# A change to a kernel

A Trainium2 kernel in raw Bass. Each change is traced through the code before it is run; then its result is given, and at the end why.

## The inputs

The reference program's inputs, by name, type and shape:

~~~text
L0_attn_a_x: float32 [8, 512, 128]
L0_attn_a_W_in: float32 [128, 256]
L0_attn_a_b_in: float32 [256]
L0_attn_a_W_gate: float32 [128, 256]
L0_attn_a_b_gate: float32 [256]
L0_attn_a_conv_w: float32 [256, 1, 4]
L0_attn_a_conv_b: float32 [256]
L0_attn_a_A_log: float32 [256, 16]
L0_attn_a_D_skip: float32 [256]
L0_attn_a_W_delta: float32 [256, 256]
L0_attn_a_b_delta: float32 [256]
L0_attn_a_W_B: float32 [256, 16]
L0_attn_a_W_C: float32 [256, 16]
L0_attn_a_W_out: float32 [256, 128]
L0_attn_a_b_out: float32 [128]
L0_attn_b_w_qkv: float32 [128, 384]
L0_attn_b_b_qkv: float32 [384]
L0_attn_b_w_out: float32 [128, 128]
L0_attn_b_b_out: float32 [128]
L0_ffn_wg: float32 [8, 128]
L0_ffn_bg: float32 [8]
L0_ffn_Wgate: float32 [8, 512, 128]
L0_ffn_Wup: float32 [8, 512, 128]
L0_ffn_Wdown: float32 [8, 128, 512]
~~~

## The kernel

This version passes the check below. Parts that the changes do not touch are left out, as marked.

~~~python
import concourse.bass as bass
from concourse import mybir
# ... lines 3 to 9 stand in the diff
    ACT = mybir.ActivationFunctionType
    AX = mybir.AxisListType
    if stages is None:
        stages = ("ssm", "moe", "att", "moe")
    B, L, D = x.shape
    P = 128
    T = B * L // P
    TB = L // P
    DI = w_in.shape[1]
    J = DI // P
    NS = w_b.shape[1]
    KC = conv_w.shape[2]
    PAD = KC - 1
    E = router_w.shape[0]
# ... lines 24 to 29 stand in the diff
    G = 4
    R = NH // G
    STRIDE, WINDOW = 32, 64
    KS_N = L // STRIDE
# ... lines 34 to 37 left out
    TR = len(TERMS_Q) * DH
    ctx = ExitStack()
    with ctx:
        def sb(name, shape, dt=fp32):
            return ctx.enter_context(nc.sbuf_tensor(name, shape, dt))
        def sem(name):
            return ctx.enter_context(nc.semaphore(name))
        ts, ds = bass.ts, bass.ds
        bank = [ctx.enter_context(nc.psum_tensor(f"bank{i}", [P, 512], fp32)) for i in range(2)]
        score = [ctx.enter_context(nc.psum_tensor(f"score{i}", [P, 4, BAND], fp32)) for i in range(2)]
        bank += [score[i // 2][:, 2 * (i % 2):2 * (i % 2) + 2, :].rearrange("p a b -> p (a b)") for i in range(4)]
        bank += [ctx.enter_context(nc.psum_tensor(f"bank{i}", [P, 512], fp32)) for i in range(6, 8)]
        X = sb("X", [P, T, D])
        xnT = sb("xnT", [P, T * P])
        ident = sb("ident", [P, P])
        ones_row = sb("ones_row", [1, P])
        stats = sb("stats", [P, T, 6])
        mv = sb("mv", [P, T, 2])
# ... lines 56 to 62 stand in the diff
        rb_sb = sb("rb_sb", [P, E])
        wg_sb = sb("wg_sb", [P, E, HID])
        wu_sb = sb("wu_sb", [P, E, HID])
        wd_sb = sb("wd_sb", [P, E, HC, D])
        scr = ExitStack()
        def tmp(name, shape, dt=fp32):
            return scr.enter_context(nc.sbuf_tensor(name, shape, dt))
# ... lines 70 to 105 left out
        bank_b, bank_c = bank[0], bank[1]
        bank_da = [bank[2], bank[3]]
        bank_y = [bank[4], bank[5]]
# ... lines 109 to 123 stand in the diff
        wqkv_sb = tmp("wqkv_sb", [P, 3 * D])
        wo_sb = tmp("wo_sb", [P, G, D])
        bo_row = tmp("bo_row", [1, D])
# ... lines 127 to 149 left out
        scr.close()
        band_q = consts_b[:, 0:BAND]
# ... lines 152 to 157 stand in the diff
        s_lnst = sem("s_lnst")
        s_var = sem("s_var")
        s_std = sem("s_std")
        s_rstd = sem("s_rstd")
        s_xn = sem("s_xn")
        s_xt = sem("s_xt")
        s_xnT = sem("s_xnT")
# ... lines 165 to 186 left out
        s_op = sem("s_op")
        s_res = sem("s_res")
# ... lines 189 to 202 stand in the diff
        a_wo = sem("a_wo")
        a_xt = sem("a_xt")
# ... lines 205 to 229 left out
        a_rd = sem("a_rd")
        a_on = sem("a_on")
# ... lines 232 to 239 stand in the diff
            for c in range(4):
                sp.dma_start(X[:, ts(c, T // 4), :], xv[:, ts(c, T // 4), :]).then_inc(s_x[c], 16)
            nc_allow = ctx.enter_context(nc.allow_non_contiguous_dma(reason="small per-channel vectors"))
            if "ssm" in stages:
# ... lines 244 to 259 left out
                for dst, src in loads:
                    sp.dma_start(dst, src).then_inc(s_w, 16)
            if "moe" in stages:
                for dst, src in [
                    (rw_sb[:, :], router_w.rearrange("e d -> d e")),
                    (rb_sb[:, :], router_b.rearrange("(a e) -> a e", a=1).to_broadcast([P, E])),
# ... lines 266 to 276 stand in the diff
                         (bqk_sb[:, :], b_qkv[0:2 * D].rearrange("(c p) -> p c", p=P)),
                         (bv_all[:, :, :], bv.rearrange("(a h d) -> a h d", a=1, h=NH).to_broadcast([P, NH, DH])),
                         (consts_f[:, :], att_consts)]
# ... lines 280 to 282 left out
                for dst, src in loads:
                    sp.dma_start(dst, src).then_inc(a_w, 16)
                sp.wait_ge(a_cst, 1)
# ... lines 286 to 300 left out
                def stack_max(b, p):
                    sp.wait_ge(a_mp, 2 * b + 2)
                    for z in range(2):
                        for t in range(3):
                            at = 64 * z + TR + t
                            sp.dma_start(qs[at:at + 1, p, :, :], m_p[ts(z, NH // 2), t, :]).then_inc(a_ml[p], 16)
# ... lines 307 to 309 left out
                with sp.Fori(0, (B - 2) // 2) as i:
# ... lines 311 to 320 stand in the diff
                sp.wait_ge(a_res, B)
            ov = out.rearrange("b (t p) d -> p (b t) d", p=P)
            for c in range(4):
                sp.dma_start(ov[:, ts(c, T // 4), :], X[:, ts(c, T // 4), :]).then_inc(s_out, 16)
            sp.wait_ge(s_out, 64)
        @block.gpsimd
        def _(pool):
# ... lines 328 to 335 stand in the diff
            nc.gpsimd.affine_select(out=ident[:, :], in_=ident[:, :], compare_op=ALU.not_equal, fill=1.0,
                                    base=0, pattern=[[-1, P]], channel_multiplier=1).then_inc(s_cst, 1)
            for k in range(3):
                if k:
                    pool.wait_ge(s_cst, 3 + k)
                nc.gpsimd.affine_select(out=pick[:, :, :], in_=pick[:, :, :], compare_op=ALU.not_equal,
                                        fill=1.0, base=-2 * NS * k, pattern=[[-1, 2 * NS], [0, P]],
                                        channel_multiplier=1).then_inc(s_cst, 1)
            pool.wait_ge(s_cst, 6)
# ... lines 345 to 373 left out
            if "ssm" in stages:
# ... lines 375 to 378 left out
                with pool.Fori(0, (B - 2) // 2) as i:
# ... lines 380 to 390 stand in the diff
                nc.gpsimd.memset(ks[:, :, :, :], 1.0).then_inc(a_cst, 1)
# ... lines 392 to 410 left out
                def att_split_max(b, p):
# ... lines 412 to 415 left out
                    nc.gpsimd.tensor_tensor(m_p[:, 2, :], m_r[:, :], m_p[:, 1, :], ALU.subtract).then_inc(a_mp, 1)
# ... lines 417 to 421 left out
                att_next(1, 1)
# ... lines 423 to 440 stand in the diff
                if k in (0, 2):
                    nc.scalar.activation(xz[:, p, k // 2, PAD:], ps[:, :], ACT.Identity,
                                         bias=b_in_sb[:, k // 2:k // 2 + 1]).then_inc(s_unita, 1)
                elif k in (1, 3):
                    if k == 1 and not (isinstance(b, int) and b == 0):
                        act.wait_ge(s_silu, b)
                    nc.scalar.activation(lin[:, k // 2, :], ps[:, :], ACT.Identity,
                                         bias=b_gate_sb[:, k // 2:k // 2 + 1]).then_inc(s_unita, 1)
                elif k in (4, 5):
                    nc.scalar.activation(lin[:, J + k - 4, :], ps[:, :], ACT.Identity,
                                         bias=conv_b_sb[:, k - 4:k - 3]).then_inc(s_unita, 1)
# ... lines 452 to 486 left out
            def ssm_batch(b, p, first, last):
# ... lines 488 to 490 left out
                for n in range(NS):
# ... lines 492 to 500 left out
                    elif not last:
# ... lines 502 to 507 stand in the diff
                    act.wait_ge(a_st, 16 * b)
                nc.scalar.activation(qk_p[:, :, 0, :], qk_f[:, :, :], ACT.Copy).then_inc(a_sa, 1)
                act.wait_ge(a_sp, 2 * b + 1)
                nc.scalar.activation(qk_p[:, :, 1, :], qk_r[:, :, :], ACT.Copy).then_inc(a_sa, 1)
            def att_split_max(b, p, k):
# ... lines 513 to 515 left out
                nc.scalar.activation(m_f[:, :], bank[0][0:NH, :], ACT.Copy).then_inc(a_ma, 1)
# ... lines 517 to 542 left out
            for k, stage in enumerate(stages):
                layer_norm(k)
                if stage == "ssm":
                    act.wait_ge(s_w, 16 * 18)
                    nc.scalar.activation(a_exp[:, :, :], a_log_sb[:, :, :], ACT.Exp).then_inc(s_aneg, 1)
# ... lines 548 to 553 left out
                    with act.Fori(0, (B - 2) // 2) as i:
                        ssm_batch(2 * i + 1, 1, False, False)
# ... lines 556 to 576 stand in the diff
                    att_split(1, 1)
                    att_exps(0, 0)
                    att_split_max(1, 1, 0)
                    with act.Fori(0, (B - 2) // 2) as i:
# ... lines 581 to 587 left out
        def _(pe):
# ... lines 589 to 602 stand in the diff
                        pe.wait_ge(s_unita, 9 * b - 1)
                elif k == 1:
                    if not (isinstance(b, int) and b == 0):
                        pe.wait_ge(s_unita, 9 * b)
                elif k == 7:
                    if not (isinstance(b, int) and b < 2):
                        pe.wait_ge(s_res, b - 1)
# ... lines 610 to 660 left out
            def ssm_batch(b, p, first, last):
# ... lines 662 to 664 left out
                for n in range(NS):
# ... lines 666 to 678 left out
                    if not first and n == 5:
                        ssm_out(b - 1, 1 - p, False)
# ... lines 681 to 686 stand in the diff
                    if isinstance(b, int) and b == 1:
                        pe.wait_ge(a_ma, 1)
                    else:
                        pe.wait_ge(a_res, b - 1)
                    pe.wait_ge(a_ms, 2 * b)
                for c in range(2):
                    mm = nc.tensor.matmul(bank[c][:, :], wqkv_sb[:, ts(c, D)], xt[:, p, :], start=True, stop=True)
                mm.then_inc(a_qk, 1)
# ... lines 695 to 743 left out
            def att_heads(b, p, k, last):
                TM = TR + 3
# ... lines 746 to 829 left out
            for k, stage in enumerate(stages):
                layer_norm(k)
                if stage == "ssm":
# ... lines 833 to 835 left out
                    pe.wait_ge(s_cst, 6)
# ... lines 837 to 839 left out
                    with pe.Fori(0, (B - 2) // 2) as i:
                        ssm_batch(2 * i + 1, 1, False, False)
# ... lines 842 to 885 stand in the diff
                    pe.wait_ge(a_cst, 10)
                    pe.wait_ge(s_cst, 7)
# ... lines 888 to 897 left out
        @block.vector
# ... lines 899 to 934 stand in the diff
                    dve.wait_ge(s_da, 2 * NS * (b - 1))
                vec.scalar_tensor_tensor(out=dt[:, p, :, :], in0=pre_dt[:, :, :], scalar=0.0, in1=soft[:, :, :],
                                         op0=ALU.max, op1=ALU.add).then_inc(s_dt, 1)
# ... lines 938 to 960 left out
            def ssm_batch(b, p, first, last):
# ... lines 962 to 982 left out
                if last:
# ... lines 984 to 1002 stand in the diff
                then(vec.tensor_reduce(top[:, 4, :], lrank[:, :, :], AX.X, ALU.max))
                then(vec.tensor_tensor(one1[:, :, :], fallb, big(top[:, 4, :]), ALU.is_equal))
# ... lines 1005 to 1027 stand in the diff
                    dve.wait_ge(a_sp, 2 * b)
                vec.tensor_scalar(qk_f[:, 0, :], bank[0][:, :], bqk_sb[:, 0:1], DH ** -0.5, ALU.add, ALU.mult)
                vec.tensor_scalar(qk_f[:, 1, :], bank[1][:, :], bqk_sb[:, 1:2], None, ALU.add).then_inc(a_qf, 1)
# ... lines 1031 to 1079 left out
            for k, stage in enumerate(stages):
                layer_norm(k)
                if stage == "ssm":
                    dve.wait_ge(s_w, 16 * 18)
                    dve.wait_ge(s_cst, 3)
                    for j in range(J):
                        for t in range(KC):
                            vec.tensor_scalar(conv_diag[:, j, t, :], ident[:, :], conv_w_sb[:, j, t:t + 1], None,
                                              ALU.mult).then_inc(s_diag, 1)
# ... lines 1089 to 1091 left out
                    with dve.Fori(0, (B - 2) // 2) as i:
                        ssm_batch(2 * i + 1, 1, False, False)
# ... lines 1094 to 1129 stand in the diff
                    att_inputs(0, 0)
                    att_maxima(0)
                    att_step(0, 0)
                    with dve.Fori(0, (B - 2) // 2) as i:
# ... lines 1134 to 1143 left out
def kernel(**inputs):
# ... lines 1145 to 1149 left out
    arrays, args = {}, []
    for name in _INS:
# ... lines 1152 to 1158 left out
        args.append(nc.dram_tensor(f"in_{name}_dram", a.shape, _mybir.dt.from_np(a.dtype), kind="ExternalInput").ap())
# ... lines 1160 to 1163 left out
    neg = lambda seen: _np.where(seen, 0.0, -1.0e30)
    spread = (p == 32 * (_np.arange(128)[None, :] // 32) + 8) * 1.0
# ... lines 1166 to 1171 stand in the diff
    r = _run(nc, [arrays], core_ids=[0])
    return r.results[0]["out_0_dram"]
~~~

## The check

Each version is built for the chip and then run in the instruction-level simulator with its race detector on. The run must end, and the outputs must be finite and agree with the reference within bounds. A version can fail by a data race, a semaphore race, a deadlock, NaN or inf, wrong values, a read of memory that it has not written, or a refusal by the build. The simulator fills memory that was never written with NaN and refuses most reads of bytes that still belong to an earlier tile.

## Change 1, to the kernel above

~~~diff
--- before.py
+++ after.py
@@ -3,7 +3,7 @@
 from contextlib import ExitStack
 def hybrid_layer_kernel(nc, x, w_in, b_in, w_gate, b_gate, conv_w, conv_b, a_log, d_skip, w_delta,
                         b_delta, w_b, w_c, ssm_w_out, ssm_b_out, w_qkv, b_qkv, att_w_out, att_b_out,
-                        router_w, router_b, ffn_gate, ffn_up, ffn_down, att_consts, out, stages=None):
+                        router_w, router_b, ffn_gate, ffn_up, ffn_down, att_consts, moe_consts, out, stages=None):
     fp32 = mybir.dt.float32
     bf16 = mybir.dt.bfloat16
     ALU = mybir.AluOpType
@@ -24,6 +24,10 @@
     HID = ffn_gate.shape[2]
     HC = HID // P
     EPS = 1e-5
+    TH = T // 2
+    NB = (2 * P * TH + E * (P - 1)) // P
+    ROUTE_STEPS = 28
+    OF_PARITY = ((NB + 1) // 2, NB // 2)
     AHEAD = 4
     NH = 16
     DH = D // NH
@@ -56,7 +60,7 @@
         std = sb("std", [P, T])
         rstd = sb("rstd", [P, T])
         eps_col = sb("eps_col", [P, 1])
-        fall = sb("fall", [P, E])
+        zeros = sb("zeros", [P, D])
         xn = sb("xn", [P, 2, TB, D])
         identb = sb("identb", [P, P], bf16)
         rw_sb = sb("rw_sb", [P, E])
@@ -109,15 +113,41 @@
         bank_pre = [bank[6], bank[7]]
         scr.close()
         scr = ExitStack()
-        logits = tmp("logits", [P, T, E])
-        lrank = tmp("lrank", [P, T, E])
-        rest = tmp("rest", [P, T, E])
-        one1 = tmp("one1", [P, T, E])
-        one2 = tmp("one2", [P, T, E])
-        wts = tmp("wts", [P, T, E])
-        top = tmp("top", [P, 8, T])
-        sg = tmp("sg", [P, 2, L])
-        ht = tmp("ht", [P, 2, HC, L])
+        xna = tmp("xna", [P, T, D])
+        logits = tmp("logits", [P, TH, E])
+        lrank = tmp("lrank", [P, TH, E])
+        rest = tmp("rest", [P, TH, E])
+        one1 = tmp("one1", [P, TH, E])
+        one2 = tmp("one2", [P, TH, E])
+        both = tmp("both", [P, TH, E])
+        top = tmp("top", [P, 6, TH])
+        pick_w = tmp("pick_w", [P, 2, 2, TH])
+        tot = tmp("tot", [P, E, TH])
+        upto = tmp("upto", [P, E, TH])
+        over = tmp("over", [P, E, TH])
+        n_blocks = tmp("n_blocks", [P, E])
+        ends = tmp("ends", [P, E])
+        starts = tmp("starts", [P, E])
+        place = tmp("place", [P, E, TH])
+        placed = tmp("placed", [P, 2, TH, E])
+        row_f = tmp("row_f", [P, 2, TH])
+        row = tmp("row", [P, 2, 2, TH], mybir.dt.uint32)
+        ended = tmp("ended", [1, NB, E])
+        expert_f = tmp("expert_f", [1, NB])
+        expert = tmp("expert", [1, 2, NB], mybir.dt.int32)
+        mc = tmp("mc", [P, 2 * P + E * TH + TH + NB + E + E])
+        xg = tmp("xg", [P, 2, D])
+        xgT = tmp("xgT", [P, 2, P])
+        sg = tmp("sg", [P, 2, HID])
+        hid = tmp("hid", [P, 2, HID])
+        hidT = tmp("hidT", [P, 2, HC, P])
+        y_sb = tmp("y_sb", [P, 2, D])
+        yg = tmp("yg", [P, 2, 2, TH, D])
+        mc_parts, at = [], 0
+        for n in (P, P, E * TH, TH, NB, E, E):
+            mc_parts.append(mc[:, at:at + n])
+            at += n
+        before, ones_sq, keep, thresholds, counting, fall, ones_e = mc_parts
         scr.close()
         scr = ExitStack()
         xt = tmp("xt", [P, 2, L])
@@ -152,6 +182,8 @@
         band_k = consts_b[:, BAND:2 * BAND]
         far_k = consts_b[:, 2 * BAND:]
         den_pick = consts_f[:, 2 * BAND + L:]
+        sorted_x = [nc.dram_tensor(f"sorted_x{c}", (NB * P, D), fp32).ap() for c in range(2)]
+        sorted_y = [nc.dram_tensor(f"sorted_y{c}", (NB * P, D), fp32).ap() for c in range(2)]
         qk_dram = nc.dram_tensor("qk_parts", (2, 2, 3, P, L), bf16).ap()
         s_x = [sem(f"s_x{c}") for c in range(4)]
         s_cst = sem("s_cst")
@@ -189,14 +221,30 @@
         s_wf = sem("s_wf")
         s_lg = sem("s_lg")
         s_rt = sem("s_rt")
-        s_re2 = sem("s_re2")
+        s_df = sem("s_df")
         s_re = sem("s_re")
+        s_both = sem("s_both")
+        s_pr = sem("s_pr")
+        s_row = sem("s_row")
+        s_mc = sem("s_mc")
+        s_z = sem("s_z")
+        s_xna = sem("s_xna")
+        s_sc = sem("s_sc")
+        s_xl = [sem(f"s_xl{p}") for p in range(2)]
+        s_tx = sem("s_tx")
+        s_xgT = sem("s_xgT")
         s_g = sem("s_g")
+        s_sg = sem("s_sg")
         s_up = sem("s_up")
-        s_sg = sem("s_sg")
+        s_hd = sem("s_hd")
+        s_th = sem("s_th")
         s_ht = sem("s_ht")
         s_dn = sem("s_dn")
-        s_mx = sem("s_mx")
+        s_yb = sem("s_yb")
+        s_ys = [sem(f"s_ys{p}") for p in range(2)]
+        s_yg = [sem(f"s_yg{g}") for g in range(TB)]
+        s_a1 = sem("s_a1")
+        s_ad = sem("s_ad")
         s_out = sem("s_out")
         a_w = sem("a_w")
         a_cst = sem("a_cst")
@@ -232,8 +280,6 @@
         a_op = sem("a_op")
         a_res = sem("a_res")
         block = ctx.enter_context(nc.Block())
-        n_ln = len(stages)
-        ssm_loads = 0
         @block.sync
         def _(sp):
             xv = x.rearrange("b (t p) d -> p (b t) d", p=P)
@@ -266,11 +312,41 @@
                     (wg_sb[:, :, :], ffn_gate), (wu_sb[:, :, :], ffn_up), (wd_sb[:, :, :, :], ffn_down),
                 ]:
                     sp.dma_start(dst, src).then_inc(s_wf, 16)
-            if "att" in stages:
-                if "ssm" in stages:
+                sp.wait_ge(s_cst, 3)
+                for c in range(2):
+                    sp.dma_start(sorted_x[c].rearrange("(n p) d -> p n d", p=P),
+                                 zeros[:, None, :].to_broadcast([P, NB, D])).then_inc(s_z, 16)
+            def moe_blocks(m, c):
+                q = 2 * m + c
+                sp.wait_ge(s_sc, 16 * 2 * TH * (q + 1))
+                def load(j, p):
+                    if not (isinstance(j, int) and j < 2):
+                        sp.wait_ge(s_tx, q * NB + j - 1)
+                    sp.dma_start(xg[:, p, :], sorted_x[c][ts(j, P), :]).then_inc(s_xl[p], 16)
+                def store(j, p):
+                    sp.wait_ge(s_yb, q * NB + j + 1)
+                    sp.dma_start(sorted_y[c][ts(j, P), :], y_sb[:, p, :]).then_inc(s_ys[p], 16)
+                load(0, 0)
+                load(1, 1)
+                load(2, 0)
+                with sp.Fori(0, (NB - 3) // 2) as i:
+                    for p in range(2):
+                        load(2 * i + 3 + p, 1 - p)
+                        store(2 * i + p, p)
+                for j in range(NB - 3, NB):
+                    store(j, j % 2)
+            def moe(k):
+                m = stages[:k].count("moe")
+                if k and stages[k - 1] == "ssm":
                     sp.wait_ge(s_res, B)
-                if "moe" in stages:
-                    sp.wait_ge(s_mx, B * E)
+                elif k:
+                    sp.wait_ge(a_res, B)
+                sp.dma_start(mc[:, :], moe_consts).then_inc(s_mc, 16)
+                for c in range(2):
+                    moe_blocks(m, c)
+            def attention(k):
+                if k and stages[k - 1] == "moe":
+                    sp.wait_ge(s_ad, T)
                 sp.wait_ge(s_cst, 7)
                 bv = b_qkv[2 * D:]
                 loads = [(wqkv_sb[:, :], w_qkv), (bo_row[:, :], att_b_out.rearrange("(a n) -> a n", a=1)),
@@ -311,10 +387,14 @@
                     for p in range(2):
                         stack(2 * i + 2 + p, p)
                         stack_max(2 * i + 2 + p, p)
+            for k, stage in enumerate(stages):
+                if stage == "moe":
+                    moe(k)
+                elif stage == "att":
+                    attention(k)
             last = stages[-1]
-            n_moe = stages.count("moe")
             if last == "moe":
-                sp.wait_ge(s_mx, n_moe * B * E)
+                sp.wait_ge(s_ad, T * stages.count("moe"))
             elif last == "ssm":
                 sp.wait_ge(s_res, B)
             else:
@@ -328,8 +408,7 @@
             nc.gpsimd.memset(ident[:, :], 0.0).then_inc(s_cst, 1)
             nc.gpsimd.memset(ones_row[:, :], 1.0)
             nc.gpsimd.memset(eps_col[:, :], EPS)
-            for e in range(E):
-                nc.gpsimd.memset(fall[:, e:e + 1], float(E - e))
+            nc.gpsimd.memset(zeros[:, :], 0.0)
             nc.gpsimd.memset(xz[:, :, :, 0:PAD], 0.0)
             nc.gpsimd.memset(pick[:, :, :], 0.0).then_inc(s_cst, 1)
             pool.wait_ge(s_cst, 2)
@@ -380,11 +459,30 @@
                     ssm_batch(2 * i + 1, 1, False)
                     ssm_batch(2 * i + 2, 0, False)
                 ssm_batch(B - 1, 1, True)
+            def moe(m):
+                for c in range(2):
+                    q = 2 * m + c
+                    pool.wait_ge(s_row, q + 1)
+                    pool.wait_ge(s_z, 32)
+                    for t in range(TH):
+                        for k in range(2):
+                            nc.gpsimd.indirect_dma_start(
+                                sorted_x[c], bass.IndirectOffsetOnAxis(ap=row[:, c, k, t:t + 1], axis=0),
+                                xna[:, TH * c + t, :], None).then_inc(s_sc, 16)
+                for c in range(2):
+                    q = 2 * m + c
+                    for p in range(2):
+                        pool.wait_ge(s_ys[p], 16 * OF_PARITY[p] * (q + 1))
+                    for t in range(TH):
+                        for k in range(2):
+                            nc.gpsimd.indirect_dma_start(
+                                yg[:, c, k, t, :], None, sorted_y[c],
+                                bass.IndirectOffsetOnAxis(ap=row[:, c, k, t:t + 1], axis=0)).then_inc(s_yg[t // TB], 16)
+            if "moe" in stages and stages[0] != "att":
+                moe(0)
             if "att" in stages:
-                if "ssm" in stages:
-                    pool.wait_ge(s_res, B)
-                if "moe" in stages:
-                    pool.wait_ge(s_mx, B * E)
+                if stages[0] == "moe" or stages[:2] == ("ssm", "moe"):
+                    pool.wait_ge(s_ad, T)
                 nc.gpsimd.memset(wo_sb[:, :, :], 0.0).then_inc(a_cst, 1)
                 nc.gpsimd.memset(va[:, :, :, :, :], 0.0).then_inc(a_cst, 1)
                 nc.gpsimd.memset(vs_[:, :, :, :], 0.0).then_inc(a_cst, 1)
@@ -423,18 +521,23 @@
                 with pool.Fori(0, (B - 2) // 2) as i:
                     att_next(2 * i + 2, 0)
                     att_next(2 * i + 3, 1)
+                if stages[-1] == "moe":
+                    moe(stages.count("moe") - 1)
         @block.scalar
         def _(act):
             def layer_norm(k):
-                act.wait_ge(s_var, k + 1)
-                if k == 0:
-                    act.wait_ge(s_cst, 2 if stages[0] == "ssm" else 7)
-                nc.scalar.activation(std[:, :], mv[:, :, 1], ACT.Sqrt, bias=eps_col[:, :]).then_inc(s_std, 1)
-                with act.Fori(0, B // 2) as i:
-                    for p in range(2):
-                        b = 2 * i + p
+                for c in range(2):
+                    act.wait_ge(s_var, 2 * k + c + 1)
+                    if k == 0 and c == 0:
+                        act.wait_ge(s_cst, 2 if stages[0] == "ssm" else 7)
+                    nc.scalar.activation(std[:, ts(c, TH)], mv[:, ts(c, TH), 1], ACT.Sqrt, bias=eps_col[:, :]).then_inc(s_std, 1)
+                    for b in range(c * B // 2, (c + 1) * B // 2):
                         act.wait_ge(s_xt, B * k + b + 1)
-                        nc.scalar.activation(xnT[:, ts(b, L)], bank[p][:, :], ACT.Copy).then_inc(s_xnT, 1)
+                        nc.scalar.activation(xnT[:, ts(b, L)], bank[b % 2][:, :], ACT.Copy).then_inc(s_xnT, 1)
+                    if stages[k] == "moe":
+                        q = 2 * stages[:k].count("moe") + c
+                        act.wait_ge(s_df, q + 1)
+                        nc.scalar.activation(top[:, 3, :], top[:, 2, :], ACT.Exp).then_inc(s_re, 1)
             def ssm_read(b, p, k):
                 act.wait_ge(s_unit, 9 * b + k + 1)
                 ps = bank_pre[(k + (k > 5)) % 2]
@@ -502,6 +605,38 @@
                         ssm_row_b(b + 1, n + AHEAD - 1 - NS)
                     if not last:
                         ssm_prepare(b + 1, 1 - p, n)
+            def moe_blocks(m, c):
+                base = (2 * m + c) * NB
+                def tokens(j, p):
+                    act.wait_ge(s_tx, base + j + 1)
+                    if not (isinstance(base + j, int) and base + j < 2):
+                        act.wait_ge(s_up, base + j - 1)
+                    nc.scalar.activation(xgT[:, p, :], bank[5][:, 0:P], ACT.Copy).then_inc(s_xgT, 1)
+                def silu(j, p):
+                    act.wait_ge(s_g, base + j + 1)
+                    if not (isinstance(base + j, int) and base + j < 2):
+                        act.wait_ge(s_hd, base + j - 1)
+                    nc.scalar.activation(sg[:, p, :], bank[p][:, :], ACT.Silu).then_inc(s_sg, 1)
+                def hidden(j, p):
+                    act.wait_ge(s_th, base + j + 1)
+                    if not (isinstance(base + j, int) and base + j < 2):
+                        act.wait_ge(s_dn, base + j - 1)
+                    nc.scalar.activation(hidT[:, p, :, :], bank[4][:, :].rearrange("p (c n) -> p c n", c=HC),
+                                         ACT.Copy).then_inc(s_ht, 1)
+                def step(j, p):
+                    silu(j, p)
+                    if not (isinstance(j, int) and j == NB - 1):
+                        tokens(j + 1, 1 - p)
+                    if not (isinstance(j, int) and j == 0):
+                        hidden(j - 1, 1 - p)
+                tokens(0, 0)
+                for j in range(4):
+                    step(j, j % 2)
+                with act.Fori(0, (NB - 5) // 2) as i:
+                    for p in range(2):
+                        step(2 * i + 4 + p, p)
+                step(NB - 1, 0)
+                hidden(NB - 1, 0)
             def att_split(b, p):
                 act.wait_ge(a_qf, b + 1)
                 if not (isinstance(b, int) and b == 0):
@@ -556,21 +691,8 @@
                         ssm_batch(2 * i + 2, 0, False, False)
                     ssm_batch(B - 1, 1, False, True)
                 elif stage == "moe":
-                    m = stages[:k].count("moe")
-                    act.wait_ge(s_rt, 12 * m + 9)
-                    nc.scalar.activation(top[:, 3, :], top[:, 2, :], ACT.Exp).then_inc(s_re, 1)
-                    with act.Fori(0, B) as b:
-                        for e in range(E):
-                            for c in range(HC):
-                                n = m * B * E * HC + b * E * HC + e * HC + c
-                                act.wait_ge(s_g, n + 1)
-                                if not (e == 0 and c < 2):
-                                    act.wait_ge(s_ht, n - 1)
-                                elif m == 0:
-                                    act.wait_ge(s_ht, b * E * HC)
-                                else:
-                                    act.wait_ge(s_ht, n - 1)
-                                nc.scalar.activation(sg[:, c % 2, :], bank[c % 2][:, :], ACT.Silu).then_inc(s_sg, 1)
+                    for c in range(2):
+                        moe_blocks(stages[:k].count("moe"), c)
                 else:
                     att_split(0, 0)
                     att_split_max(0, 0, 0)
@@ -589,14 +711,33 @@
             def layer_norm(k):
                 if k == 0:
                     pe.wait_ge(s_cst, 3)
-                with pe.Fori(0, B // 2) as i:
-                    for p in range(2):
-                        b = 2 * i + p
-                        pe.wait_ge(s_xn, B * k + b + 1)
-                        pe.wait_ge(s_xnT, B * k + b - 1 if k else 2 * i)
-                        for t in range(TB):
-                            mm = nc.tensor.transpose(bank[p][:, ts(t, P)], xn[:, p, t, :], ident[:, :])
-                        mm.then_inc(s_xt, 1)
+                moe = stages[k] == "moe"
+                for b in range(B):
+                    p = b % 2
+                    pe.wait_ge(s_xn, B * k + b + 1)
+                    if B * k + b >= 2:
+                        pe.wait_ge(s_xnT, B * k + b - 1)
+                    for t in range(TB):
+                        src = xna[:, TB * b + t, :] if moe else xn[:, p, t, :]
+                        mm = nc.tensor.transpose(bank[p][:, ts(t, P)], src, ident[:, :])
+                    mm.then_inc(s_xt, 1)
+                    if moe and b % (B // 2) == B // 2 - 1:
+                        moe_route(k, 2 * b // B)
+            def moe_route(k, c):
+                m = stages[:k].count("moe")
+                pe.wait_ge(s_xnT, B * k + (c + 1) * B // 2)
+                pe.wait_ge(s_wf, 16 * 5)
+                if c:
+                    pe.wait_ge(s_row, 2 * m + c)
+                for t in range(TH):
+                    mm = nc.tensor.matmul(bank[7][:, ts(t, E)], xnT[:, ts(TH * c + t, P)], rw_sb[:, :], start=True,
+                                          stop=True, skip_group_check=True)
+                mm.then_inc(s_lg, 1)
+                pe.wait_ge(s_both, 2 * m + c + 1)
+                flat = both[:, :, :].rearrange("p t e -> p (t e)")
+                nc.tensor.matmul(bank[6][:, 0:TH * E], ones_sq, flat, start=True, stop=True, skip_group_check=True)
+                nc.tensor.matmul(bank[6][:, TH * E:2 * TH * E], before, flat, start=True, stop=True,
+                                 skip_group_check=True).then_inc(s_pr, 1)
             def ssm_unit(b, p, k, part=None):
                 if k == 0:
                     if not (isinstance(b, int) and b == 0):
@@ -681,6 +822,62 @@
                 if last:
                     ssm_accumulate(b, NS - 1, 1)
                     ssm_out(b, p, True)
+            def moe_blocks(m, c):
+                base = (2 * m + c) * NB
+                def of(j):
+                    return pe.value_load(expert[0:1, c, ds(j, 1)], min_val=0, max_val=E - 1)
+                def tokens(j, p):
+                    pe.wait_ge(s_xl[p], 16 * ((2 * m + c) * OF_PARITY[p] + 1) + (j - p) * 8)
+                    if not (isinstance(base + j, int) and base + j < 1):
+                        pe.wait_ge(s_xgT, base + j)
+                    nc.tensor.transpose(bank[5][:, 0:P], xg[:, p, :], ident[:, :]).then_inc(s_tx, 1)
+                def gate_up(w, out, done, e, p):
+                    nc.tensor.matmul(out[:, None, :], xgT[:, p, :], w[:, ds(e, 1), :], start=True, stop=True).then_inc(done, 1)
+                def hidden(j, p):
+                    pe.wait_ge(s_hd, base + j + 1)
+                    if not (isinstance(base + j, int) and base + j < 1):
+                        pe.wait_ge(s_ht, base + j)
+                    for ch in range(HC):
+                        mm = nc.tensor.transpose(bank[4][:, ts(ch, P)], hid[:, p, ts(ch, P)], ident[:, :])
+                    mm.then_inc(s_th, 1)
+                def down(j, p, e):
+                    pe.wait_ge(s_ht, base + j + 1)
+                    if not (isinstance(base + j, int) and base + j < 2):
+                        pe.wait_ge(s_yb, base + j - 1)
+                    for ch in range(HC):
+                        mm = nc.tensor.matmul(bank[6 + p][:, None, 0:P], hidT[:, p, ch, :], wd_sb[:, ds(e, 1), ch, :],
+                                              start=(ch == 0), stop=(ch == HC - 1))
+                    mm.then_inc(s_dn, 1)
+                def step(j, p, e_before, e):
+                    pe.wait_ge(s_xgT, base + j + 1)
+                    if not (isinstance(base + j, int) and base + j < 2):
+                        pe.wait_ge(s_sg, base + j - 1)
+                    gate_up(wg_sb, bank[p], s_g, e, p)
+                    if not (isinstance(j, int) and j == NB - 1):
+                        tokens(j + 1, 1 - p)
+                    if not (isinstance(j, int) and j == 0):
+                        hidden(j - 1, 1 - p)
+                    if not (isinstance(base + j, int) and base + j < 2):
+                        pe.wait_ge(s_hd, base + j - 1)
+                    gate_up(wu_sb, bank[2 + p], s_up, e, p)
+                    if not (isinstance(j, int) and j == 0):
+                        down(j - 1, 1 - p, e_before)
+                pe.wait_ge(s_row, 2 * m + c + 1)
+                tokens(0, 0)
+                e_before = None
+                for j in range(4):
+                    e = of(j)
+                    step(j, j % 2, e_before, e)
+                    e_before = e
+                with pe.Fori(0, (NB - 5) // 2) as i:
+                    j = 2 * i + 4
+                    e = [of(j + r) for r in (-1, 0, 1)]
+                    for p in range(2):
+                        step(j + p, p, e[p], e[p + 1])
+                e_before, e = of(NB - 2), of(NB - 1)
+                step(NB - 1, 0, e_before, e)
+                hidden(NB - 1, 0)
+                down(NB - 1, 0, e)
             def att_project(b, p):
                 pe.wait_ge(a_xt, b + 1)
                 if not (isinstance(b, int) and b == 0):
@@ -842,44 +1039,8 @@
                         ssm_batch(2 * i + 2, 0, False, False)
                     ssm_batch(B - 1, 1, False, True)
                 elif stage == "moe":
-                    m = stages[:k].count("moe")
-                    pe.wait_ge(s_xnT, B * (k + 1))
-                    pe.wait_ge(s_wf, 16 * 5)
-                    for t in range(T):
-                        mm = nc.tensor.matmul(bank[7][:, ts(t, E)], xnT[:, ts(t, P)], rw_sb[:, :], start=True, stop=True,
-                                              skip_group_check=True)
-                    mm.then_inc(s_lg, 1)
-                    with pe.Fori(0, B) as b:
-                        xs = xnT[:, ts(b, L)]
-                        def down(e, g):
-                            pe.wait_ge(s_ht, m * B * E * HC + b * E * HC + (e + 1) * HC)
-                            if e or m:
-                                pe.wait_ge(s_mx, g - 1)
-                            else:
-                                pe.wait_ge(s_mx, b * E)
-                            for t in range(TB):
-                                for c in range(HC):
-                                    mm = nc.tensor.matmul(bank[6 + e % 2][:, ts(t, P)], ht[:, e % 2, c, ts(t, P)],
-                                                          wd_sb[:, e, c, :], start=(c == 0), stop=(c == HC - 1),
-                                                          skip_group_check=True)
-                            mm.then_inc(s_dn, 1)
-                        for e in range(E):
-                            for c in range(HC):
-                                n = m * B * E * HC + b * E * HC + e * HC + c
-                                first = e == 0 and c < 2
-                                if first and not m:
-                                    pe.wait_ge(s_sg, b * E * HC)
-                                else:
-                                    pe.wait_ge(s_sg, n - 1)
-                                nc.tensor.matmul(bank[c % 2][:, :], wg_sb[:, e, ts(c, P)], xs, start=True, stop=True).then_inc(s_g, 1)
-                                if first and not m:
-                                    pe.wait_ge(s_ht, b * E * HC)
-                                else:
-                                    pe.wait_ge(s_ht, n - 1)
-                                nc.tensor.matmul(bank[2 + c % 2][:, :], wu_sb[:, e, ts(c, P)], xs, start=True, stop=True).then_inc(s_up, 1)
-                            if e:
-                                down(e - 1, m * B * E + b * E + e - 1)
-                        down(E - 1, m * B * E + b * E + E - 1)
+                    for c in range(2):
+                        moe_blocks(stages[:k].count("moe"), c)
                 else:
                     pe.wait_ge(a_w, 16 * 9)
                     pe.wait_ge(a_wo, 16 * R)
@@ -899,36 +1060,36 @@
         def _(dve):
             vec = nc.vector
             def layer_norm(k):
-                if k and stages[k - 1] == "ssm":
-                    dve.wait_ge(s_res, B)
-                elif k and stages[k - 1] == "moe":
-                    dve.wait_ge(s_mx, stages[:k].count("moe") * B * E)
-                elif k:
-                    dve.wait_ge(a_res, B)
-                for c in range(4):
-                    if k == 0:
-                        dve.wait_ge(s_x[c], 16)
-                    for t in range(T // 4):
-                        vec.bn_stats(stats[:, c * T // 4 + t, :], X[:, c * T // 4 + t, :]).then_inc(s_lnst, 1)
-                dve.wait_ge(s_lnst, T * (k + 1))
-                for t in range(T):
-                    vs = vec.bn_aggr(mv[:, t, :], stats[:, t, :])
-                vs.then_inc(s_var, 1)
-                dve.wait_ge(s_std, k + 1)
-                vec.reciprocal(rstd[:, :], std[:, :]).then_inc(s_rstd, 1)
-                dve.wait_ge(s_rstd, k + 1)
-                with dve.Fori(0, B // 2) as i:
-                    for p in range(2):
-                        b = 2 * i + p
-                        if k:
+                moe = stages[k] == "moe"
+                for c in range(2):
+                    if k and stages[k - 1] == "ssm":
+                        dve.wait_ge(s_res, B)
+                    elif k and stages[k - 1] == "moe":
+                        dve.wait_ge(s_ad, T * stages[:k].count("moe"))
+                    elif k:
+                        dve.wait_ge(a_res, B)
+                    for t in range(TH * c, TH * (c + 1)):
+                        if k == 0 and t % (T // 4) == 0:
+                            dve.wait_ge(s_x[4 * t // T], 16)
+                        vec.bn_stats(stats[:, t, :], X[:, t, :]).then_inc(s_lnst, 1)
+                    dve.wait_ge(s_lnst, T * k + TH * (c + 1))
+                    for t in range(TH * c, TH * (c + 1)):
+                        vs = vec.bn_aggr(mv[:, t, :], stats[:, t, :])
+                    vs.then_inc(s_var, 1)
+                    dve.wait_ge(s_std, 2 * k + c + 1)
+                    vec.reciprocal(rstd[:, ts(c, TH)], std[:, ts(c, TH)]).then_inc(s_rstd, 1)
+                    dve.wait_ge(s_rstd, 2 * k + c + 1)
+                    for b in range(c * B // 2, (c + 1) * B // 2):
+                        if B * k + b >= 2:
                             dve.wait_ge(s_xt, B * k + b - 1)
-                        else:
-                            dve.wait_ge(s_xt, 2 * i)
                         for t in range(TB):
                             g = b * TB + t
-                            vs = vec.tensor_scalar(xn[:, p, t:t + 1, :], X[:, ds(g, 1), :], mv[:, ds(g, 1), 0], rstd[:, ds(g, 1)],
+                            dst = xna[:, g, :] if moe else xn[:, b % 2, t, :]
+                            vs = vec.tensor_scalar(dst, X[:, g, :], mv[:, g, 0:1], rstd[:, g:g + 1],
                                                    ALU.subtract, ALU.mult)
                         vs.then_inc(s_xn, 1)
+                    if moe:
+                        moe_route(stages[:k].count("moe"), c)
             def ssm_dt(b, p):
                 dve.wait_ge(s_soft, 3 * b + 3)
                 if not (isinstance(b, int) and b < 2):
@@ -984,19 +1145,21 @@
                     ssm_hc(b, NS - 1, 1)
                     ssm_finish(b, p)
                     ssm_residual(b)
-            def moe_route(m):
-                base = 12 * m
-                n = 0
+            def moe_route(m, c):
+                q = 2 * m + c
+                n = [ROUTE_STEPS * q]
                 def then(ins):
-                    nonlocal n
-                    n += 1
+                    n[0] += 1
                     ins.then_inc(s_rt, 1)
-                    dve.wait_ge(s_rt, base + n)
-                big = lambda a: a[:, :, None].to_broadcast([P, T, E])
-                fallb = fall[:, None, :].to_broadcast([P, T, E])
-                dve.wait_ge(s_lg, m + 1)
-                then(vec.tensor_tensor(logits[:, :, :], bank[7][:, 0:T * E].rearrange("p (t e) -> p t e", e=E),
-                                       rb_sb[:, None, :].to_broadcast([P, T, E]), ALU.add))
+                    dve.wait_ge(s_rt, n[0])
+                big = lambda a: a[:, :, None].to_broadcast([P, TH, E])
+                fallb = fall[:, None, :].to_broadcast([P, TH, E])
+                tile_first = lambda a: a.rearrange("p e t -> p t e")
+                expert_first = lambda a: a.rearrange("p (t e) -> p e t", e=E)
+                dve.wait_ge(s_mc, 16 * (m + 1))
+                dve.wait_ge(s_lg, q + 1)
+                then(vec.tensor_tensor(logits[:, :, :], bank[7][:, 0:TH * E].rearrange("p (t e) -> p t e", e=E),
+                                       rb_sb[:, None, :].to_broadcast([P, TH, E]), ALU.add))
                 then(vec.tensor_reduce(top[:, 0, :], logits[:, :, :], AX.X, ALU.max))
                 then(vec.tensor_tensor(one1[:, :, :], logits[:, :, :], big(top[:, 0, :]), ALU.is_equal))
                 then(vec.tensor_tensor(lrank[:, :, :], one1[:, :, :], fallb, ALU.mult))
@@ -1005,23 +1168,87 @@
                 then(vec.scalar_tensor_tensor(out=rest[:, :, :], in0=one1[:, :, :], scalar=-3.0e38, in1=logits[:, :, :],
                                               op0=ALU.mult, op1=ALU.add))
                 then(vec.tensor_reduce(top[:, 1, :], rest[:, :, :], AX.X, ALU.max))
-                then(vec.tensor_tensor(top[:, 2, :], top[:, 1, :], top[:, 0, :], ALU.subtract))
+                vec.tensor_tensor(top[:, 2, :], top[:, 1, :], top[:, 0, :], ALU.subtract).then_inc(s_df, 1)
                 then(vec.tensor_tensor(one2[:, :, :], rest[:, :, :], big(top[:, 1, :]), ALU.is_equal))
                 then(vec.tensor_tensor(lrank[:, :, :], one2[:, :, :], fallb, ALU.mult))
                 then(vec.tensor_reduce(top[:, 5, :], lrank[:, :, :], AX.X, ALU.max))
-                base2 = [7 * m]
-                def then2(ins):
-                    base2[0] += 1
-                    ins.then_inc(s_re2, 1)
-                    dve.wait_ge(s_re2, base2[0])
-                then2(vec.tensor_tensor(one2[:, :, :], fallb, big(top[:, 5, :]), ALU.is_equal))
-                dve.wait_ge(s_re, m + 1)
-                then2(vec.tensor_scalar(top[:, 6, :], top[:, 3, :], 1.0, None, ALU.add))
-                then2(vec.reciprocal(top[:, 6, :], top[:, 6, :]))
-                then2(vec.tensor_tensor(top[:, 7, :], top[:, 3, :], top[:, 6, :], ALU.mult))
-                then2(vec.tensor_tensor(one1[:, :, :], one1[:, :, :], big(top[:, 6, :]), ALU.mult))
-                then2(vec.tensor_tensor(one2[:, :, :], one2[:, :, :], big(top[:, 7, :]), ALU.mult))
-                then2(vec.tensor_tensor(wts[:, :, :], one1[:, :, :], one2[:, :, :], ALU.add))
+                then(vec.tensor_tensor(one2[:, :, :], fallb, big(top[:, 5, :]), ALU.is_equal))
+                vec.tensor_tensor(both[:, :, :], one1[:, :, :], one2[:, :, :], ALU.add).then_inc(s_both, 1)
+                dve.wait_ge(s_re, q + 1)
+                then(vec.tensor_scalar(top[:, 4, :], top[:, 3, :], 1.0, None, ALU.add))
+                then(vec.reciprocal(pick_w[:, c, 0, :], top[:, 4, :]))
+                vec.tensor_tensor(pick_w[:, c, 1, :], top[:, 3, :], pick_w[:, c, 0, :], ALU.mult)
+                dve.wait_ge(s_pr, q + 1)
+                then(vec.tensor_copy(tot[:, :, :], expert_first(bank[6][:, 0:TH * E])))
+                then(vec.tensor_tensor_scan(upto[:, :, :].rearrange("p e t -> p (e t)"), keep,
+                                            tot[:, :, :].rearrange("p e t -> p (e t)"), 0.0, ALU.mult, ALU.add))
+                then(vec.tensor_tensor(over[:, :, :], upto[:, :, TH - 1:TH].to_broadcast([P, E, TH]),
+                                       thresholds[:, None, :].to_broadcast([P, E, TH]), ALU.is_gt))
+                then(vec.tensor_reduce(n_blocks[:, :], over[:, :, :], AX.X, ALU.add))
+                then(vec.tensor_tensor_scan(ends[:, :], ones_e, n_blocks[:, :], 0.0, ALU.mult, ALU.add))
+                then(vec.tensor_tensor(starts[:, :], ends[:, :], n_blocks[:, :], ALU.subtract))
+                then(vec.tensor_tensor(upto[:, :, :], upto[:, :, :], tot[:, :, :], ALU.subtract))
+                then(vec.scalar_tensor_tensor(out=place[:, :, :], in0=starts[:, :, None].to_broadcast([P, E, TH]),
+                                              scalar=float(P), in1=upto[:, :, :], op0=ALU.mult, op1=ALU.add))
+                then(vec.tensor_tensor(place[:, :, :], place[:, :, :], expert_first(bank[6][:, TH * E:2 * TH * E]), ALU.add))
+                for k, one in enumerate((one1, one2)):
+                    then(vec.tensor_tensor(placed[:, k, :, :], one[:, :, :], tile_first(place[:, :, :]), ALU.mult))
+                then(vec.tensor_reduce(row_f[:, :, :], placed[:, :, :, :], AX.X, ALU.add))
+                vec.tensor_copy(row[:, c, :, :], row_f[:, :, :])
+                then(vec.tensor_tensor(ended[:, :, :], ends[0:1, None, :].to_broadcast([1, NB, E]),
+                                       counting[0:1, :, None].to_broadcast([1, NB, E]), ALU.is_le))
+                then(vec.tensor_reduce(expert_f[:, :], ended[:, :, :], AX.X, ALU.add))
+                vec.tensor_scalar(expert[:, c, :], expert_f[:, :], float(E - 1), None, ALU.min).then_inc(s_row, 1)
+                assert n[0] == ROUTE_STEPS * (q + 1), n[0]
+            def moe_add(m, c, t, r):
+                n = (2 * m + c) * TH // 2 + r
+                for k in range(2):
+                    if k:
+                        dve.wait_ge(s_a1, n + 1)
+                    for g in range(2):
+                        xs = X[:, ds(TH * c + t + g, 1), :]
+                        vs = vec.scalar_tensor_tensor(out=xs, in0=yg[:, c, k, ds(t + g, 1), :],
+                                                      scalar=pick_w[:, c, k, ds(t + g, 1)], in1=xs,
+                                                      op0=ALU.mult, op1=ALU.add)
+                    vs.then_inc(s_ad if k else s_a1, 2 if k else 1)
+            def moe_blocks(m, c):
+                q = 2 * m + c
+                base = q * NB
+                def hidden(j, p):
+                    dve.wait_ge(s_up, base + j + 1)
+                    dve.wait_ge(s_sg, base + j + 1)
+                    if not (isinstance(base + j, int) and base + j < 2):
+                        dve.wait_ge(s_th, base + j - 1)
+                    vec.tensor_tensor(hid[:, p, :], sg[:, p, :], bank[2 + p][:, :], ALU.mult).then_inc(s_hd, 1)
+                def result(j, p):
+                    dve.wait_ge(s_dn, base + j + 1)
+                    if not (q == 0 and isinstance(j, int) and j < 2):
+                        dve.wait_ge(s_ys[p], 16 * q * OF_PARITY[p] + (j - p) * 8)
+                    vec.tensor_copy(y_sb[:, p, :], bank[6 + p][:, 0:P]).then_inc(s_yb, 1)
+                def step(j, p):
+                    hidden(j, p)
+                    if not (isinstance(j, int) and j == 0):
+                        result(j - 1, 1 - p)
+                for j in range(4):
+                    step(j, j % 2)
+                pairs, adds = (NB - 5) // 2, TH // 2 if c else 0
+                with dve.Fori(0, pairs - adds) as i:
+                    for p in range(2):
+                        step(2 * i + 4 + p, p)
+                if adds:
+                    for g in range(TB):
+                        dve.wait_ge(s_yg[g], 16 * 2 * TB * q)
+                    with dve.Fori(0, adds) as i:
+                        for p in range(2):
+                            step(2 * (i + pairs - adds) + 4 + p, p)
+                        moe_add(m, 0, 2 * i, i)
+                step(NB - 1, 0)
+                result(NB - 1, 0)
+                if c:
+                    for r in range(TH // 2):
+                        if r % 2 == 0:
+                            dve.wait_ge(s_yg[r // 2], 16 * 2 * TB * (q + 1))
+                        moe_add(m, 1, 2 * r, r)
             def att_inputs(b, p):
                 dve.wait_ge(a_qk, b + 1)
                 if not (isinstance(b, int) and b == 0):
@@ -1094,36 +1321,8 @@
                         ssm_batch(2 * i + 2, 0, False, False)
                     ssm_batch(B - 1, 1, False, True)
                 elif stage == "moe":
-                    m = stages[:k].count("moe")
-                    dve.wait_ge(s_wf, 16 * 5)
-                    moe_route(m)
-                    with dve.Fori(0, B) as b:
-                        def add(e):
-                            g = m * B * E + b * E + e
-                            dve.wait_ge(s_dn, g + 1)
-                            if e or m:
-                                dve.wait_ge(s_mx, g)
-                            for t in range(TB):
-                                gt = b * TB + t
-                                xs = X[:, ds(gt, 1), :]
-                                vs = vec.scalar_tensor_tensor(out=xs, in0=bank[6 + e % 2][:, None, ts(t, P)],
-                                                              scalar=wts[:, ds(gt, 1), e], in1=xs,
-                                                              op0=ALU.mult, op1=ALU.add)
-                            vs.then_inc(s_mx, 1)
-                        for e in range(E):
-                            for c in range(HC):
-                                n = m * B * E * HC + b * E * HC + e * HC + c
-                                dve.wait_ge(s_up, n + 1)
-                                dve.wait_ge(s_sg, n + 1)
-                                if e or m:
-                                    dve.wait_ge(s_dn, m * B * E + b * E + e - 1)
-                                else:
-                                    dve.wait_ge(s_dn, b * E)
-                                vec.tensor_tensor(ht[:, e % 2, c, :], sg[:, c % 2, :], bank[2 + c % 2][:, :],
-                                                  ALU.mult).then_inc(s_ht, 1)
-                            if e:
-                                add(e - 1)
-                        add(E - 1)
+                    for c in range(2):
+                        moe_blocks(stages[:k].count("moe"), c)
                 else:
                     dve.wait_ge(a_w, 16 * 9)
                     dve.wait_ge(a_cst, 10)
@@ -1166,6 +1365,12 @@
     consts = _np.concatenate([neg(near | (c % 32 == 0)), neg(near | (p % 32 == 0)), neg(~covered), spread], axis=1)
     arrays["att_consts"] = _np.ascontiguousarray(consts.astype(_np.float32))
     args.append(nc.dram_tensor("att_consts", consts.shape, _mybir.dt.float32, kind="ExternalInput").ap())
+    full = lambda a: _np.broadcast_to(_np.asarray(a, _np.float32)[None, :], (128, len(a)))
+    routing = _np.concatenate([(p < _np.arange(128)[None, :]) * 1.0, _np.ones((128, 128)),
+                               full((_np.arange(8 * 16) % 16 > 0) * 1.0), full(128 * _np.arange(16)),
+                               full(_np.arange(39)), full(8 - _np.arange(8)), full(_np.ones(8))], axis=1)
+    arrays["moe_consts"] = _np.ascontiguousarray(routing.astype(_np.float32))
+    args.append(nc.dram_tensor("moe_consts", routing.shape, _mybir.dt.float32, kind="ExternalInput").ap())
     shape = inputs["L0_attn_a_x"].shape
     args.append(nc.dram_tensor("out_0_dram", shape, _mybir.dt.float32, kind="ExternalOutput").ap())
     hybrid_layer_kernel(nc, *args)
~~~

### Trace

1. Hunks in order.
   - Signature and constants: `moe_consts`, `TH`, `NB`, `ROUTE_STEPS = 28`, `OF_PARITY`.
   - SBUF: `fall` becomes `zeros`. The MoE scratch is rebuilt (`xna`, routing tiles, `mc`, `xg`…`yg`).
   - DRAM: `sorted_x`, `sorted_y`. New semaphores `s_df`…`s_ad`.
   - SP: zero fill, block loads and stores, per-stage functions.
   - Pool: indirect scatter and gather.
   - ACT, PE, DVE: layer norm in two halves with routing inside; blocks on banks 0-7; the adds.
   - Host: `moe_consts`.

2. Sizes. The literals `8 * 16`, `arange(16)` and `arange(39)` match E = 8, TH = 16, T = 32. NB = (4096 + 1016) // 128 = 39. With 512-column banks and D = 128: L = 512, TB = 4, B = 8, HID = 512, HC = 4. `mc` has 256 + 128 + 16 + 39 + 8 + 8 = 455 columns, and the host concatenates the same order. `OF_PARITY` is (20, 19). The largest new tiles are `yg` at 32 KiB and `xna` at 16 KiB per partition. With about 86 KiB of visible resident tiles this is far below 208 KiB.

3. Does `ROUTE_STEPS` match? Counting `then` calls: 6 through the first tie break (two are in unprinted context, where the old route had the same ones), `rest` and `top[1]` make 8, the `one2` part reaches 12, add and reciprocal 14, `tot` 15, scan 16, over 17, blocks 18, ends 19, starts 20, `upto` 21, `place` 23, `placed` 25, `row_f` 26, `ended` 27, `expert_f` 28. It agrees.

4. Routing arithmetic. `keep` is zero at t = 0, so the scan restarts per expert. `over` counts ceil(n/128). `before` is p < column, so its product is the count in lower partitions. Rows are unique and below 39*128, since the rounded-up blocks total at most 39. Unused blocks count 8 experts and are clamped to 7. Padding rows are zeros from the `s_z` fill, which Pool waits for; in the second MoE they hold finite old rows.

5. Routing order. PE matmuls into bank 7 after `s_xnT` 4 and `s_wf` 80; that also covers `rb_sb`, whose removed DVE wait is reached through `s_lg`. DVE waits `s_mc`, which covers `fall`. `both` goes by `s_both` to PE, and bank 6 returns by `s_pr`. ACT takes `s_df`, then gives `s_re`. The c = 1 route reuses bank 7 after `pe.wait_ge(s_row, 2 * m + c)`. No cycle: PE, ACT and DVE all visit four batches, then the route.

6. Block loop, first trips. PE step 0: gate, tokens(1), up. ACT: silu(0), tokens(1). DVE: hidden(0). Step 1: gate, tokens(2), hidden(0), up, down(0). SP load(2) waits `s_tx` 1; load(3) waits `s_tx` 2, which step 1 provides before store(0). Middle trip i = 8 on SP loads 19 and 20 and stores 16 and 17. The last trip, i = 17, loads 37 and 38 and stores 34 and 35, and the tail stores 36 to 38. PE's Fori covers j = 4..37, then 38.

7. NB is odd, so block 38 of c = 0 and block 0 of c = 1 both use slot 0, while the wait is `base + j - 1` = 38. Is bank 0 overwritten early? PE's `hidden(NB - 1, 0)` waits `s_hd` 39, so silu and multiply are done. Bank 6: tokens(0) of c = 1 needs a load issued after SP's `store(38)` waited `s_yb` 39. `y_sb` slot 0 waits `s_ys[0]` 320, all twenty stores. The slots are safe.

8. Adds. c = 1 has 17 pairs: 9 plain, then 8 with `moe_add(m, 0, ...)`. The wait is `s_yg[g]` ≥ 128 for m = 0, all eight gathers of that group. The c = 1 gathers need `s_ys` of every c = 1 store, which needs later DVE results, so they cannot feed this wait. `s_a1` goes 0..8 and on to 16; `s_ad` ends at 32 = T, which SP, Pool and DVE wait for before reusing scratch.

9. DMA semaphores with several DMAs in flight. `s_xl[p]` and `s_ys[p]` hold one DMA at a time per parity: load j waits for the transpose of j-2, and store j follows a result that waited for store j-2. These waits are exact.

10. `s_sc` is different. Pool, for c = 0, issues 32 indirect scatters, each `.then_inc(s_sc, 16)`, total 512. It then runs `pool.wait_ge(s_row, q + 1)` for c = 1 and issues 32 more on the same `s_sc`. SP waits `s_sc` ≥ 16*2*16*1 = 512 and then loads from `sorted_x[0]`.

11. Does anything hold the second 32 until the first have landed, or until SP passed its wait? `s_row` 2 comes from DVE's route for c = 1, which depends on `X`, `s_xnT`, `s_lg`, `s_df` and `s_pr`; none depends on `s_sc`. `s_z` 32 is already met. Pool itself has no wait on `s_sc`. So early increments of c = 1 scatters can fill the count of 512 while one engine of a c = 0 scatter is still writing. The Trainium skill's DMA page says a DMA's sixteen engines finish independently, and that two DMAs in flight sharing one semaphore let a later one's early completions pass the earlier wait. One Pool queue does not cure it: order holds per engine at best, not across the sixteen.

12. The data consequence is a load of rows of `sorted_x[0]` not yet scattered. In timing, routing for c = 1 takes long, so values would usually be right; a detector that checks which increments may meet a wait would object regardless. The same shape recurs for q = 2 and 3.

13. Remaining places. `zeros` is filled before the `s_cst` 3 increment that SP waits for. Scatters use unique rows. Operands are legal: one PSUM input per DVE instruction, Pool touches none. `value_load` of `expert` follows `s_row`.

14. Weighing. Only `s_sc` lacks an ordering line; every other shared semaphore is per parity or per group with exact totals. A semaphore race at SP's wait for 512 is the likeliest first failure. A pass remains possible if the checker treats the Pool DMA queue as completing in order.

Verdict before the run: it fails with a semaphore race (chance of passing: 39 in 100).

### Result

The version failed with a semaphore race.

~~~text
SemaphoreRace: SP (I-85) waits for semaphore $147 s_sc >= 512, which can be met by Pool (I-946) (incremented it to 16), Pool (I-949) (incremented it to 32), Pool (I-952) (incremented it to 48), Pool (I-955) (incremented it to 64), Pool (I-958) (incremented it to 80), Pool (I-961) (incremented it to 96), Pool (I-964) (incremented it to 112), Pool (I-967) (incremented it to 128), Pool (I-970) (incremented it to 144), Pool (I-973) (incremented it to 160), Pool (I-976) (incremented it to 176), Pool (I-979) (incremented it to 192), Pool (I-982) (incremented it to 208), Pool (I-985) (incremented it to 224), Pool (I-988) (incremented it to 240), Pool (I-991) (incremented it to 256), Pool (I-994) (incremented it to 272), Pool (I-997) (incremented it to 288), Pool (I-1000) (incremented it to 304), Pool (I-1003) (incremented it to 320), Pool (I-1006) (incremented it to 336), Pool (I-1009) (increme
~~~

## Trying a fix

Steps 10 and 11 found this fault. SP (I-85) is the wait for `s_sc` >= 512; the printed Pool increments start at 16 and rise by 16, and the message is cut before its end. A repair can keep the c = 1 increments out of that count.

~~~diff
--- before.py
+++ after.py
@@ -230,5 +230,5 @@
         s_z = sem("s_z")
         s_xna = sem("s_xna")
-        s_sc = sem("s_sc")
+        s_sc = [sem(f"s_sc{c}") for c in range(2)]
         s_xl = [sem(f"s_xl{p}") for p in range(2)]
         s_tx = sem("s_tx")
@@ -319,5 +319,5 @@
             def moe_blocks(m, c):
                 q = 2 * m + c
-                sp.wait_ge(s_sc, 16 * 2 * TH * (q + 1))
+                sp.wait_ge(s_sc[c], 16 * 2 * TH * (m + 1))
                 def load(j, p):
                     if not (isinstance(j, int) and j < 2):
@@ -469,5 +469,5 @@
                             nc.gpsimd.indirect_dma_start(
                                 sorted_x[c], bass.IndirectOffsetOnAxis(ap=row[:, c, k, t:t + 1], axis=0),
-                                xna[:, TH * c + t, :], None).then_inc(s_sc, 16)
+                                xna[:, TH * c + t, :], None).then_inc(s_sc[c], 16)
                 for c in range(2):
                     q = 2 * m + c
~~~

Each half now counts its own 32 scatters: 512 for m = 0 and 1024 for m = 1. The m = 1 scatters wait for `s_row`, whose routing follows the first MoE's stores and adds, so they come after SP's earlier waits. One more semaphore is used, likely within the 256 on the core, of which some are reserved. `s_yg`, `s_xl` and `s_ys` recount as ordered. The main risk is a data race or wrong value that the first stop hid, in the indirect DMAs or the block loops. Chance of passing: 77 in 100.

The patched version passed the check.

The run confirms that separate counts clear the race at SP's wait, and no hidden second fault showed; the patched version was not run on a chip. The patch cures the fault and adds no wait: the c = 1 scatters may still be in flight while SP loads from `sorted_x[0]`. It gives up one more semaphore and no part of the change.

## Why change 1 failed

The rule that decides the case is that, where a wait counts DMA increments, an increment which it did not count is safe only when it is ordered after the wait or after the increments that it counted. The c = 1 scatters were ordered after neither. The Trainium skill's DMA page gives the ground: a DMA's sixteen engines finish independently. Before the change the MoE read `xnT` in SBUF and had no scatter to count. A chip could load rows not yet scattered; not run.

The trace in hindsight. Steps 10 and 11 decided it and hold.

Step 3 says "two are in unprinted context"; both are printed, the reduce into `top[:, 4, :]` and the `one1` comparison after it. The total of 28 holds.

Step 5 gives PE's wait before the first route as `s_xnT` 4. The call passes no `stages`, so the first MoE is k = 1, and `B * k + (c + 1) * B // 2` is 12 for c = 0. The order it describes still holds.

Step 6 says of `s_tx` 2 "which step 1 provides"; `tokens(0, 0)` gives 1 and `tokens(j + 1, 1 - p)` in step 0 gives 2. Its conclusion that load(3) gets through still holds.

Step 12's remark that values would usually be right is a timing guess, not run. Step 14 says that every other shared semaphore is per parity or per group; `s_z` and `s_wf` are neither, and each is waited for at the total of all its DMAs. That only `s_sc` lacks an ordering line still holds. The result settles step 14's doubt: the checker does not take Pool's DMAs as completing in order. The run of the patched version met no fault at the other semaphores in the simulator.

To carry over. When a DMA phase is split into halves that share one counting semaphore, check that the second half's issue is ordered after the wait for the first half's total, or after the increments which that wait counts; a wait in between on a semaphore that follows from neither does not make the count exact.
